# A change to a kernel

A Trainium2 kernel in raw Bass. Each change is traced through the code before it is run; then its result is given, and at the end why.

## The inputs

From the reference program:

~~~python
kernel_name = 'mk_sandwich_d1_jaxref_r8_1482c4'
_drawn_inputs = setup_inputs
def setup_inputs(seed: int=0):
    np.random.seed(seed)
    _w = jnp.asarray
    def _L0_attn_setup():
        import jax, jax.numpy as jnp
        import numpy as np
        B, N, E = (2, 256, 256)
        H, D = (16, 128)
        BASE = 10000.0
        def rope(t, offset=0):
            d = t.shape[-1]
            pos = jnp.arange(t.shape[1], dtype=jnp.float32) + offset
            inv = BASE ** (-jnp.arange(0, d, 2, dtype=jnp.float32) / d)
            ang = pos[:, None] * inv[None, :]
            cos = jnp.cos(ang)[None, :, None, :]
            sin = jnp.sin(ang)[None, :, None, :]
            t1, t2 = (t[..., :d // 2], t[..., d // 2:])
            return jnp.concatenate([t1 * cos - t2 * sin, t2 * cos + t1 * sin], axis=-1)
        key = jax.random.key(seed)
        ks = jax.random.split(key, 6)
        s = lambda k, shape, fan: jax.random.normal(k, shape, jnp.float32) / np.sqrt(fan)
        return {'x': jax.random.normal(ks[0], (B, N, E), jnp.float32), 'Wq': s(ks[1], (H * D, E), E), 'Wkv': s(ks[2], (2 * D, E), E), 'Wkvh': s(ks[3], (2 * H, E), E), 'Wg': s(ks[4], (2 * H, E), E), 'Wout': s(ks[5], (E, H * D), H * D)}
    _L0_attn_in = _L0_attn_setup()
    def _L0_ffn_setup():
        import jax, jax.numpy as jnp
        import numpy as np
        GROUP_SIZE = 64
        def ternary_quant(w_fp32, g=GROUP_SIZE):
            w = w_fp32.astype(jnp.bfloat16)
            w_g = w.reshape(-1, g)
            scale = jnp.clip(jnp.mean(jnp.abs(w_g), axis=-1, keepdims=True), 1e-08, None)
            q = jnp.clip(jnp.round(w_g / scale), -1, 1)
            w_hat = (q * scale).reshape(w.shape)
            return w + jax.lax.stop_gradient(w_hat - w)
        def rms_norm(x):
            eps = jnp.finfo(x.dtype).eps.astype(jnp.float32)
            xf = x.astype(jnp.float32)
            inv = jax.lax.rsqrt(jnp.mean(xf * xf, axis=-1, keepdims=True) + eps)
            return (xf * inv).astype(x.dtype)
        key = jax.random.key(seed)
        k1, k2, k3 = jax.random.split(key, 3)
        B, S, D = (2, 256, 256)
        H = 4 * D
        x = jax.random.normal(k1, (B, S, D), dtype=jnp.float32).astype(jnp.bfloat16)
        w_gate_up = jax.random.normal(k2, (2 * H, D), dtype=jnp.float32) * 0.02
        w_proj = jax.random.normal(k3, (D, H), dtype=jnp.float32) * 0.02
        return {'x': x, 'w_gate_up': w_gate_up, 'w_proj': w_proj}
    _L0_ffn_in = _L0_ffn_setup()
    _d = {'L0_attn_x': _L0_attn_in['x'], 'L0_attn_Wq': _L0_attn_in['Wq'], 'L0_attn_Wkv': _L0_attn_in['Wkv'], 'L0_attn_Wkvh': _L0_attn_in['Wkvh'], 'L0_attn_Wg': _L0_attn_in['Wg'], 'L0_attn_Wout': _L0_attn_in['Wout'], 'L0_ffn_w_gate_up': _L0_ffn_in['w_gate_up'], 'L0_ffn_w_proj': _L0_ffn_in['w_proj']}
    _x0 = _d['L0_attn_x']
    _d['L0_attn_x'] = jax.random.normal(jax.random.fold_in(jax.random.key(seed), 1), (16, 256, 256), dtype=_x0.dtype)
    del _x0
    return _d
def setup_inputs(seed=0):
    import zlib
    import numpy as np
    out = dict(_drawn_inputs(seed))
    spreads = {}
    factors = {}
    for name, (base, spread) in spreads.items():
        noise = np.random.default_rng([zlib.crc32(name.encode()), seed]).standard_normal(out[name].shape)
        drawn = base * np.exp(spread * noise) if base else spread * noise
        out[name] = jnp.asarray(drawn.astype(out[name].dtype))
    for name, factor in factors.items():
        out[name] = (out[name] * factor).astype(out[name].dtype)
    return out
~~~

## The kernel

This version passes the check below. Parts that the changes do not touch are left out, as marked.

~~~python
from contextlib import ExitStack
import numpy as np
import concourse.bass as bass
from concourse import mybir
F32 = mybir.dt.float32
F32R = mybir.dt.float32r
BF16 = mybir.dt.bfloat16
ACT = mybir.ActivationFunctionType
ALU = mybir.AluOpType
AX = mybir.AxisListType
P = 128
BATCH, N, E = 16, 256, 256
H, D = 16, 128
# ... lines 14 to 18 left out
NT = N // P
ET = E // P
TILES = BATCH * NT
HP = 2
PAIRS = H // HP
STEPS = BATCH * PAIRS
# ... lines 25 to 46 stand in the diff
CHUNKS = 6
# ... lines 48 to 52 left out
def sandwich_kernel(nc, x, wq, wkv, wkvh, wg, wout, wgu, wproj, rope, out):
    ctx = ExitStack()
    with ctx:
        def sb(name, shape, dt=F32):
            return ctx.enter_context(nc.sbuf_tensor(name, shape, dt))
        def sem(name):
            return ctx.enter_context(nc.semaphore(name))
# ... lines 60 to 65 left out
        whg_lo = sb("whg_lo", [P, ET, P], F32R)
        wo_hi = sb("wo_hi", [P, H, E], F32R)
        wo_lo = sb("wo_lo", [P, H, E], F32R)
# ... lines 69 to 92 stand in the diff
            n = int(np.prod(shape))
            a = arena[:, used[0]:used[0] + n]
            used[0] += n
            assert used[0] <= ARENA
            if len(shape) == 2:
                a = a.rearrange("p (a b) -> p a b", b=shape[1])
            return a
# ... lines 100 to 102 left out
        q_swap = [carve(HP, N) for _ in range(2)]
        kh_all = [carve(HP, N) for _ in range(4)]
        y_at = used[0]
# ... lines 106 to 112 stand in the diff
        k_cos, k_swap = carve(N), carve(N)
        gate_e = carve(N)
        v_flat = carve(N)
        coef = carve(N)
        k_turned = carve(N)
        kv_cum = [carve(N) for _ in range(2)]
        small = carve(128)
# ... lines 120 to 131 left out
        QF = 4
# ... lines 133 to 156 left out
        squares.append(carve(FT, N))
        res = [spare[:, i * NT * E:(i + 1) * NT * E].rearrange("p (t e) -> p t e", e=E) for i in range(2)]
        x2_hi, x2_lo = xt_hi, xt_lo
# ... lines 160 to 166 stand in the diff
        ln2_stat = small[:, 66:78].rearrange("p (t a) -> p t a", a=6)
        ln2_agg = small[:, 78:82].rearrange("p (t a) -> p t a", a=2)
        ln2_rstd = small[:, 82:84]
# ... lines 170 to 185 left out
        kh_dram = nc.dram_tensor("kh_rows", [BATCH, H, N], F32, kind="Internal").ap()
        psum = ctx.enter_context(nc.psum_tensor("psum", [P, 8, 512], F32))
# ... lines 188 to 197 stand in the diff
        zeroed = sem("zeroed")
        tables_in = sem("tables_in")
        x_first, x_second, x_half, x_rest = (sem(f"x_{k}") for k in ("first", "second", "half", "rest"))
        w_in = {k: sem(f"w_in_{k}") for k in ("q0", "q1", "kv", "hg", "o")}
        w_turned, w_hi_done, w_lo_done = sem("w_turned"), sem("w_hi_done"), sem("w_lo_done")
        ln1_stats, ln1_aggr, ln1_eps, ln1_inv, ln1_biased, ln1_done = (
            sem(f"ln1_{k}") for k in ("stats", "aggr", "eps", "inv", "biased", "done"))
        xt_turned, xt_hi_done, xt_lo_done = sem("xt_turned"), sem("xt_hi_done"), sem("xt_lo_done")
        x_moved = sem("x_moved")
        kg_ready, k_swapped, k_cos_done, k_sin_done, k_ready = (
# ... lines 208 to 215 stand in the diff
            sem(k) for k in ("y_copied", "ln2_stats", "ln2_aggr", "ln2_eps", "ln2_inv", "ln2_biased"))
        ln2_done, x1_done = sem("ln2_done"), sem("x1_done")
        ln1_neg, ln2_neg = sem("ln1_neg"), sem("ln2_neg")
        last_lo_done = sem("last_lo_done")
        q_ready, q_swapped, q_cosined, q_sined, q_roped = (
# ... lines 221 to 230 stand in the diff
                                     "turned", "copied"))
        wgu_placed, wpr_placed = sem("wgu_placed"), sem("wpr_placed")
        x2_stats, x2_aggr, x2_eps, x2_neg, x2_inv, x2_biased, x2_norm, x2_turned, x2_hi_done, x2_lo_done = (
            sem(f"x2_{k}") for k in ("stats", "aggr", "eps", "neg", "inv", "biased", "norm", "turned", "hi_done",
# ... lines 235 to 245 left out
        def at_least(eng, s, value):
            if not (isinstance(value, int) and value <= 0):
                eng.wait_ge(s, value)
        def pair_at(g0, s, lag):
            g = g0 + (s - lag)
            if isinstance(g0, int) and not 0 <= g < STEPS:
                return None
            return g, (s - lag) % PAIRS, s < lag
        def front_at(g0, s, stage):
            if g0 == 0 and FIRST.get(stage) == s:
                return PAIRS
            if g0 + 2 * PAIRS < STEPS and AHEAD.get(stage) == s:
                return g0 + 2 * PAIRS
            if 0 < g0 and g0 + PAIRS < STEPS and FRONT.get(stage) == s:
                return g0 + PAIRS
# ... lines 261 to 266 left out
        def head_count(g, j):
            return g * HP + (j + 1)
# ... lines 269 to 274 left out
        def chunks_done(c0, of=1):
# ... lines 276 to 312 left out
        FIRST_BANK = S_BANK[1]
# ... lines 314 to 335 left out
        def _(sp):
# ... lines 337 to 358 left out
            def spread_kh(g0, p):
# ... lines 360 to 366 left out
                elif is_first(g, -1):
# ... lines 368 to 373 stand in the diff
                    sp.dma_start(moved[b * 32:(b + 1) * 32, :].rearrange("q (a g) -> q a g", a=4),
                                 flat[:, b * P:(b + 1) * P]).then_inc(landed, 16)
            def batch(g0, par, steps):
                for s in range(steps):
# ... lines 378 to 414 left out
                    if c0 is not None:
# ... lines 416 to 421 stand in the diff
            sp.dma_start(X[:, 2 * NT:half, :], tile_rows[:, 2 * NT:half, :]).then_inc(x_half, 16)
# ... lines 423 to 437 left out
        def _(pool):
# ... lines 439 to 442 left out
            nc.gpsimd.memset(mask[:, :], 0.0).then_inc(zeroed, 1)
            nc.gpsimd.memset(minus_one, -1.0).then_inc(zeroed, 1)
            pool.wait_ge(zeroed, 6)
            for m in (ident, ident_bf):
# ... lines 447 to 454 stand in the diff
                    at_least(pool, ln1_done, c0)
                    nc.gpsimd.tensor_tensor(ln1_rstd, ln1_agg[:, :, 1], eps[:, 0:1].to_broadcast([P, NT]), ALU.add)\
                        .then_inc(ln1_eps, PAIRS)
                    nc.gpsimd.tensor_tensor(ln1_minus, ln1_agg[:, :, 0], minus_one, ALU.mult).then_inc(ln1_neg, PAIRS)
# ... lines 459 to 462 left out
                nc.gpsimd.tensor_tensor(ln1_bias, ln1_minus, ln1_rstd, ALU.mult).then_inc(ln1_biased, PAIRS)
# ... lines 464 to 470 stand in the diff
                nc.gpsimd.tensor_tensor(ln2_rstd, ln2_rstd, minus_half[:, 0:NT], ALU.pow).then_inc(ln2_inv, PAIRS)
                pool.wait_ge(ln2_inv, c0 + PAIRS)
                pool.wait_ge(ln2_neg, c0 + PAIRS)
                nc.gpsimd.tensor_tensor(ln2_bias, ln2_minus, ln2_rstd, ALU.mult).then_inc(ln2_biased, PAIRS)
# ... lines 475 to 478 left out
            def queries_sin(g0, s):
                at = pair_at(g0, s, LAG["rope"])
                if at:
                    g, p, _ = at
                    swap, spread = q_swap[p % 2], sinq.unsqueeze(1).to_broadcast([P, HP, N])
                    pool.wait_ge(q_swapped, g + 1)
                    nc.gpsimd.tensor_tensor(swap, swap, spread, ALU.mult).then_inc(q_sined, 1)
            def queries_add(g0, s):
                at = pair_at(g0, s, LAG["rope"])
                if at:
                    g, p, _ = at
                    pool.wait_ge(q_sined, g + 1)
                    pool.wait_ge(q_cosined, g + 1)
                    at_least(pool, s_ready, (g - 2) * HP + HP)
# ... lines 493 to 502 stand in the diff
                        pool.wait_ge(k_scaled, 1)
                    nc.gpsimd.tensor_tensor(k_head[p % 2], keys[par].unsqueeze(1).to_broadcast([P, HP, N]), kh_all[p % 4],
                                            ALU.mult).then_inc(k_scaled, 1)
            def normalise(g0, s):
# ... lines 507 to 516 stand in the diff
                    pool.wait_ge(wt_summed, chunks_done(c0))
                    nc.gpsimd.tensor_scalar(w_scale, w_sums, 1.0 / GROUP, 1e-8, ALU.mult, ALU.max).then_inc(wt_scaled, ROUND)
                    nc.gpsimd.tensor_scalar(w_half, w_sums, 0.5 / GROUP, 0.5e-8, ALU.mult, ALU.max)\
# ... lines 520 to 598 left out
            def batch(g0, par, steps):
                for s in range(steps):
# ... lines 601 to 612 left out
                    c0 = front_at(g0, s, "invert")
                    if c0 is not None:
                        invert_x(c0)
# ... lines 616 to 624 stand in the diff
                    weights_scale(g0, s)
                    place_down(g0, s)
                    if first_unit_at(g0, s, "invert"):
# ... lines 628 to 637 left out
        def _(pe):
            def three_passes(o, pairs_hi_lo, start=True, stop=True, skip=False):
                passes = [ab for ah, al, bh, bl in pairs_hi_lo for ab in ((ah, bh), (ah, bl), (al, bh))]
                for i, (a, b) in enumerate(passes):
                    last = nc.tensor.matmul(o, a, b, start=start and i == 0, stop=stop and i == len(passes) - 1,
                                            skip_group_check=skip)
                return last
# ... lines 645 to 721 left out
            def turn_values(c0, par):
                pe.wait_ge(v_taken, c0 - PAIRS)
                for t in range(NT):
                    last = nc.tensor.transpose(F_BANK[:, N + t * 2 * H:N + (t + 1) * 2 * H],
                                               kv_cum[par][0:2 * H, t * P:(t + 1) * P], ident[0:2 * H, 0:2 * H])
                last.then_inc(vh_turned, PAIRS)
                for t in range(NT):
                    last = nc.tensor.transpose(F_BANK[:, t * D:(t + 1) * D], v_flat[:, t * P:(t + 1) * P], ident[:, :])
# ... lines 730 to 736 stand in the diff
                last.then_inc(vh_turned, PAIRS)
            def spread_first():
                pe.wait_ge(cum_done, PAIRS)
                for j in range(HP):
                    last = nc.tensor.matmul(S_BANK[0][:, j * N:(j + 1) * N], ident[0:2 * H, j:j + 1].to_broadcast([2 * H, P]),
                                            kv_cum[0][0:2 * H, :], start=True, stop=True, skip_group_check=True)
                last.then_inc(kh_spread, 1)
            def project(g0, par, s):
                at = pair_at(g0, s, LAG["project"])
                if at:
# ... lines 747 to 752 left out
                    for j in range(HP):
                        h = p * HP + j
                        last = three_passes(Q_BANK[:, j * N:(j + 1) * N],
# ... lines 756 to 758 left out
            def score(g0, par, s):
                at = pair_at(g0, s, LAG["score"])
                if at:
                    g, p, _ = at
                    q, kt = q_rot[p % 2], k_head[p % 2]
# ... lines 764 to 774 stand in the diff
            def turn(g0, par, s):
# ... lines 776 to 806 stand in the diff
                    g, p, back = at
                    pe.wait_ge(o_lo_done, g + 1)
# ... lines 809 to 821 left out
            def weights_turn(g0, s):
                c0 = chunk_at(g0, s, "turn")
                if c0 is not None:
# ... lines 825 to 827 left out
                    for a in range(FF // P):
                        last = nc.tensor.transpose(b[:, a * P:(a + 1) * P], w_tern[:, a * P:(a + 1) * P], ident_bf[:, :])
                    last.then_inc(wt_turned, ROUND)
            def up(u, i, c):
                if c == 0:
                    pe.wait_ge(x2_lo_done, u + 1)
                if u == 0 and c == 0:
                    pe.wait_ge(q_swapped, STEPS)
# ... lines 836 to 842 stand in the diff
                    at_least(pe, gone, u * (FT // FC) + (c - 1))
                    for j in range(FC):
                        col = half * FF + (c * FC + j) * P
                        parts = [(k, part[i]) for k in range(ET) for part in (x2_hi, x2_lo)]
                        for n, (k, part) in enumerate(parts):
                            last = nc.tensor.matmul(bank[c % 2 * 2 + half][:, j * N:(j + 1) * N], wgu_t[:, k, col:col + P],
                                                    part[:, k, :], start=n == 0 and j == 0, stop=n == len(parts) - 1,
                                                    skip_group_check=True)
# ... lines 851 to 916 left out
            def batch(g0, par, steps):
                for s in range(steps):
# ... lines 919 to 959 left out
                    if first_unit_at(g0, s, "turn"):
                        turn_x2(0, 0)
                    project_out(g0, par, s)
# ... lines 963 to 969 stand in the diff
            turn_weight(1)
            keep_busy(F_BANK, 3)
# ... lines 972 to 977 left out
        def _(act):
# ... lines 979 to 1012 left out
            def swap_first_keys():
                act.wait_ge(k_sin_done, PAIRS)
                nc.scalar.activation(k_swap[0:D // 2, :], k_turned[D // 2:D, :], ACT.Copy).then_inc(k_swapped, 16)
                nc.scalar.activation(k_swap[D // 2:D, :], k_turned[0:D // 2, :], ACT.Copy).then_inc(k_swapped, 16)
            def gates(c0):
# ... lines 1018 to 1029 stand in the diff
                nc.scalar.activation(v_flat, F_BANK[:, 0:N], ACT.Copy).then_inc(v_taken, PAIRS)
            def copy_y(c0):
                act.wait_ge(y_added, c0 + PAIRS)
                act.wait_ge(ln2_done, c0 + PAIRS)
                nc.scalar.activation(y_sb.rearrange("p t e -> p (t e)"), Y_BANK, ACT.Copy).then_inc(y_copied, PAIRS)
            def swap(g0, s):
                at = pair_at(g0, s, LAG["swap"])
                if at:
                    g, p, _ = at
# ... lines 1039 to 1042 left out
                    nc.scalar.activation(flat[0:half, :], Q_BANK[half:D, :], ACT.Copy)
                    nc.scalar.activation(flat[half:D, :], Q_BANK[0:half, :], ACT.Copy).then_inc(q_swapped, 1)
            def exponent(g0, s):
# ... lines 1046 to 1058 stand in the diff
                at = pair_at(g0, s, LAG["turn"])
                if at:
                    g, p, back = at
                    vh = vh_col[par ^ back]
                    at_least(act, o_ready, g - 1)
                    if p == 0:
# ... lines 1065 to 1074 stand in the diff
                    g, p, _ = at
                    act.wait_ge(o_ready, g + 1)
                    at_least(act, y_added, g - 1)
                    nc.scalar.activation(o_hi[p % 2].rearrange("p h n -> p (h n)"), O_BANK, ACT.Copy).then_inc(o_hi_done, 1)
# ... lines 1079 to 1156 left out
            def batch(g0, par, steps):
                for s in range(steps):
# ... lines 1159 to 1166 left out
                    c0 = front_at(g0, s, "gates")
                    if c0 is not None:
                        gates(c0)
# ... lines 1170 to 1178 stand in the diff
                    if g0 == STEPS:
                        split_o(g0, s)
                    swap(g0, s)
# ... lines 1182 to 1203 left out
                    if first_unit_at(g0, s, "up"):
                        activate(0, 0, 0)
# ... lines 1206 to 1212 stand in the diff
# ... lines 1213 to 1223 left out
        def _(dve):
# ... lines 1225 to 1246 left out
                    nc.vector.bn_aggr(ln1_agg[:, t, :], ln1_stat[:, t, :]).then_inc(ln1_aggr, PAIRS // NT)
# ... lines 1248 to 1254 stand in the diff
            def split_x(c0, par):
                dve.wait_ge(xt_hi_done, c0 + PAIRS)
                nc.vector.tensor_tensor(xt_lo[par][:, :, :].rearrange("p k n -> p (k n)"), F_BANK if c0 else FIRST_BANK,
# ... lines 1258 to 1290 left out
            def sum_kv(c0, par):
                dve.wait_ge(kvw_done, c0 + PAIRS)
                at_least(dve, kh_stored, c0 * (16 // PAIRS) - 16)
# ... lines 1294 to 1308 stand in the diff
            def stats_y(c0):
# ... lines 1310 to 1316 left out
            def scale_first():
                dve.wait_ge(kh_spread, 1)
# ... lines 1319 to 1324 stand in the diff
                    g, p, _ = at
                    dve.wait_ge(q_ready, g + 1)
                    at_least(dve, q_roped, g - 1)
                    nc.vector.tensor_tensor(q_cos[p % 2], heads(Q_BANK, N), cosq.unsqueeze(1).to_broadcast([P, HP, N]),
                                            ALU.mult).then_inc(q_cosined, 1)
            def maxima(g0, s, j):
# ... lines 1331 to 1344 stand in the diff
                at = pair_at(g0, s, LAG["softmax"])
# ... lines 1346 to 1365 stand in the diff
                    g, p, _ = at
                    dve.wait_ge(o_hi_done, g + 1)
# ... lines 1368 to 1527 left out
            def batch(g0, par, steps):
# ... lines 1529 to 1534 stand in the diff
                    weights_sign(g0, s)
# ... lines 1536 to 1573 left out
                        weigh_kv(c0)
# ... lines 1575 to 1583 stand in the diff
                    weights_above(g0, s)
# ... lines 1585 to 1587 left out
                    if g0 < STEPS:
# ... lines 1589 to 1607 stand in the diff
                            weight_lo(i)
# ... lines 1609 to 1640 left out
    cos, sin = np.cos(ang), np.sin(ang)
# ... lines 1642 to 1655 left out
~~~

## The check

Each version is built for the chip and then run in the instruction-level simulator with its race detector on. The run must end, and the outputs must be finite and agree with the reference within bounds. A version can fail by a data race, a semaphore race, a deadlock, NaN or inf, wrong values, a read of memory that it has not written, or a refusal by the build. The simulator fills memory that was never written with NaN and refuses most reads of bytes that still belong to an earlier tile.

## Change 1, to the kernel above

~~~diff
--- before.py
+++ after.py
@@ -25,22 +25,22 @@
 FT = FF // P
 MASKED = -1e30
 ARENA = 15360
-LAG = dict(project=0, cos=0, swap=0, key=0, rope=1, score=1, softmax=2, turn=3, value=4, out=5)
+LAG = dict(project=0, cos=0, swap=0, key=0, rope=1, score=1, softmax=2, turn=4, value=5, out=6)
 DRAIN = LAG["out"] + 3
 VH_STEP = 1
 FRONT = dict(move=-1, turn=0, split=0, split_lo=1, keys=1, gates=2, gates_one=2, key_cos=3, key_swap=3, key_rope=4,
-             decay_a=3, decay_b=4, coef=5, weigh=5, sum=5, store=6, made=5, taken=5, turned=6, values_hi=7, values_lo=7, vh=7)
+             decay_a=3, decay_b=4, coef=5, weigh=5, sum=5, store=6, made=5, taken=5, turned=6, values_copy=7, vh=7)
 AHEAD = dict(stats_a=3, stats_b=4, invert=5, norm_a=6, norm_b=6, move=7)
 FIRST = dict(stats_a=0, stats_b=0, invert=0, norm_a=1, norm_b=1, turn=2, split=2, split_lo=3, keys=3, gates=4,
              gates_one=4, key_cos=5, key_swap=5, key_rope=6, decay_a=5, decay_b=6, coef=6, weigh=6, sum=6,
-             store=6, values=6, values_hi=7, values_lo=7, vh_late=7)
-TAIL = dict(copy=5, stats=7, invert=9, norm_a=11, norm_b=12, add=14)
-TAIL_LAST = dict(copy=5, stats=6, invert=6, norm_a=7, norm_b=7, add=7)
+             store=6, values=6, values_copy=7, vh_late=7)
+TAIL = dict(copy=6, stats=8, invert=10, norm_a=12, norm_b=13, add=15)
+TAIL_LAST = dict(copy=6, stats=7, invert=7, norm_a=8, norm_b=8, add=8)
 FLAG = dict(stats=0, norm=1, turn=1, up=2, sum=3, down=3, z=3, out=4)
 FDRAIN = FLAG["out"]
 FLEAD = 8
-UNIT0 = dict(stats=-4, invert=-3, norm_a=-2, norm_b=-1, turn=0, split=0, split_lo=1, up=PAIRS + 1, multiply=PAIRS + 2)
-FSTART = PAIRS + 1
+UNIT0 = dict(stats=-4, invert=-3, norm_a=-2, norm_b=-1, turn=0, split=0, split_lo=1, up=PAIRS + 2, multiply=PAIRS + 3)
+FSTART = PAIRS + 2
 FC = 2
 WSTEP = dict(cast=5, sum=6, scale=7, above=9, below=10, decide=14, sign=16, change=17, finish=18, turn=23, copy=23,
              store_chunk=23, next_load=13)
@@ -69,24 +69,26 @@
         tables = sb("tables", [P, 4, N])
         ident = sb("ident", [P, P])
         ident_bf = sb("ident_bf", [P, P], BF16)
-        mask = sb("mask", [P, HP * P])
+        mask = sb("mask", [P, 3 * P])
         ones = sb("ones", [P, 1])
         minus_half = sb("minus_half", [P, NT])
         eps = sb("eps", [P, 1])
         moved = sb("moved", [P, NT * E])
+        blocks = [sb(f"blocks{i}", [P, 4 * P]) for i in range(2)]
+        inverses = sb("inverses", [P, 64])
+        T_third = sb("T_third", [P, HP * 3 * P])
         cosq, sinq, cosk, sink = (tables[:, i, :] for i in range(4))
         xt_hi = [sb(f"xt_hi{i}", [P, ET, N], F32R) for i in range(2)]
         xt_lo = [sb(f"xt_lo{i}", [P, ET, N], F32R) for i in range(2)]
-        vals_hi = [sb(f"vals_hi{i}", [P, NT, D], F32R) for i in range(2)]
-        vals_lo = [sb(f"vals_lo{i}", [P, NT, D], F32R) for i in range(2)]
+        vals = [sb(f"vals{i}", [P, NT, D]) for i in range(2)]
         vh_col = [sb(f"vh_col{i}", [P, NT, 2 * H]) for i in range(2)]
         o_hi_all = sb("o_hi", [P, 2, HP, N], F32R)
         o_lo_all = sb("o_lo", [P, 2, HP, N], F32R)
         o_hi = [o_hi_all[:, i, :, :] for i in range(2)]
         o_lo = [o_lo_all[:, i, :, :] for i in range(2)]
         spare = sb("spare", [P, 2 * NT * E])
-        pt_split = sb("pt_split", [P, 2, 2, 6 * P], F32R)
-        pt_hi, pt_lo = ([pt_split[:, j, i, :] for i in range(2)] for j in range(2))
+        pt_all = sb("pt", [P, 2, 6 * P])
+        pt = [pt_all[:, i, :] for i in range(2)]
         arena = sb("arena", [P, ARENA])
         used = [0]
         def carve(*shape):
@@ -106,7 +108,7 @@
         y_sb = carve(NT, E)
         y_norm = carve(NT, E)
         T_at = used[0]
-        T = [carve(HP, 3 * P) for _ in range(2)]
+        T = [carve(HP * 3 * P) for _ in range(2)] + [T_third[:, :]]
         k_head = [carve(HP, N) for _ in range(2)]
         front_at_word = used[0]
         xn = carve(NT, E)
@@ -160,7 +162,7 @@
         ht_hi, ht_lo = ([w[:, i * FT:(i + 1) * FT, :] for i in range(2)] for w in (wo_hi, wo_lo))
         nmax = [small[:, 4 * i:4 * i + 4] for i in range(4)]
         rsum = [small[:, 16 + 4 * i:20 + 4 * i] for i in range(4)]
-        rinv = [small[:, 96 + 8 * i:104 + 8 * i] for i in range(4)]
+        rinv = [inverses[:, 16 * i:16 * i + 16] for i in range(4)]
         ln1_stat = small[:, 48:60].rearrange("p (t a) -> p t a", a=6)
         ln1_agg = small[:, 60:64].rearrange("p (t a) -> p t a", a=2)
         ln1_rstd = small[:, 64:66]
@@ -188,10 +190,13 @@
         bank = [psum[:, i, :] for i in range(8)]
         Q_BANK, O_BANK, Y_BANK, F_BANK = bank[0], bank[5], bank[6], bank[7]
         S_BANK, PT_BANK = bank[1:3], bank[3:5]
+        keys_bank = psum[:, 1:3, 3 * P:4 * P]
         Z_BANK = [bank[4], bank[6]]
         heads = lambda ap, n: ap.rearrange("p (h n) -> p h n", n=n)
         by_rows = lambda rows, t: rows.rearrange("p t e -> p (t e)").rearrange("p (b k t c) -> p t k b c", b=4, k=ET, t=NT)[:, t]
         by_blocks = lambda x_tile: x_tile.rearrange("p (k b c) -> p k b c", k=ET, b=4)
+        T_rows = lambda g, j: T[g % 3][:, 0:4 * P].rearrange("p (b j r) -> p b j r", j=HP, r=P // 2)[:, :, j, :]
+        T_early = lambda g, j: T[g % 3][:, (4 + j) * P:(5 + j) * P]
         moved_in = moved[:, :].rearrange("p (a g c) -> p g a c", a=4, c=P // 4)
         turned_out = F_BANK.rearrange("p (g q a) -> p g a q", a=4, q=P // 4)
         consts = sem("consts")
@@ -208,8 +213,8 @@
             sem(k) for k in ("kg_ready", "k_swapped", "k_cos_done", "k_sin_done", "k_ready"))
         gate_exp, gate_one, decay_done, coef_done, kvw_done, cum_done = (
             sem(k) for k in ("gate_exp", "gate_one", "decay_done", "coef_done", "kvw_done", "cum_done"))
-        v_ready, v_hi_done, v_lo_done, vh_turned, vh_copied = (
-            sem(k) for k in ("v_ready", "v_hi_done", "v_lo_done", "vh_turned", "vh_copied"))
+        v_ready, vals_done, vh_turned, vh_copied = (
+            sem(k) for k in ("v_ready", "vals_done", "vh_turned", "vh_copied"))
         v_made, v_taken = sem("v_made"), sem("v_taken")
         kh_stored, kh_spread = sem("kh_stored"), sem("kh_spread")
         y_copied, ln2_stats, ln2_aggr, ln2_eps, ln2_inv, ln2_biased = (
@@ -221,10 +226,10 @@
             sem(k) for k in ("q_ready", "q_swapped", "q_cosined", "q_sined", "q_roped"))
         kh_in = [sem(f"kh_in{i}") for i in range(4)]
         k_scaled = sem("k_scaled")
-        s_ready, s_max, p_exp, p_inv, p_ready = (
-            sem(k) for k in ("s_ready", "s_max", "p_exp", "p_inv", "p_ready"))
-        pt_ready, pt_hi_done, pt_lo_done, o_ready, o_hi_done, o_lo_done, y_added = (
-            sem(k) for k in ("pt_ready", "pt_hi_done", "pt_lo_done", "o_ready", "o_hi_done", "o_lo_done", "y_added"))
+        s_ready, s_max, p_exp, p_inv, p_ready, p_exchanged, pt_filled = (
+            sem(k) for k in ("s_ready", "s_max", "p_exp", "p_inv", "p_ready", "p_exchanged", "pt_filled"))
+        pt_ready, pt_done, o_ready, o_hi_done, o_lo_done, y_added = (
+            sem(k) for k in ("pt_ready", "pt_done", "o_ready", "o_hi_done", "o_lo_done", "y_added"))
         wt_rows, wt_in, wt_stored, wt_back = (sem(f"wt_{k}") for k in ("rows", "in", "stored", "back"))
         wt_cast, wt_summed, wt_scaled, wt_above, wt_compared, wt_decided, wt_signed, wt_changed, wt_done, wt_turned, wt_copied = (
             sem(f"wt_{k}") for k in ("cast", "summed", "scaled", "above", "compared", "decided", "signed", "changed", "done",
@@ -368,6 +373,15 @@
                     sp.wait_ge(kh_stored, 16)
                 sp.dma_start(kh_all[p % 4], row.rearrange("(h n) -> h n", n=N).partition_broadcast(P))\
                   .then_inc(kh_in[p % 4], 16)
+            def exchange(g0, s):
+                at = pair_at(g0, s, LAG["softmax"])
+                if at:
+                    g = at[0]
+                    sp.wait_ge(p_ready, g + 1)
+                    at_least(sp, pt_filled, (g - 2) * HP + HP)
+                    for b in range(4):
+                        sp.dma_start(blocks[g % 2][b * 32:(b + 1) * 32, :].rearrange("q (a e) -> q a e", e=P),
+                                     T[g % 3][:, b * P:(b + 1) * P]).then_inc(p_exchanged, 16)
             def spread_blocks(rows, landed):
                 flat = rows.rearrange("p t e -> p (t e)")
                 for b in range(4):
@@ -416,6 +430,7 @@
                         rows = tern_flat[bass.ds(address(c0 * (P * FF // 2 // ROUND) - P * FF // 4), P * FF // 2)]
                         sp.wait_ge(wt_copied, chunks_done(c0) + ROUND)
                         sp.dma_start(rows.rearrange("(p f) -> p f", f=FF // 2), w_turned_bf).then_inc(wt_stored, 16)
+                    exchange(g0, s)
             store_kh(0, 0)
             for p in range(1, KH_LEAD + 2):
                 spread_kh(0, p)
@@ -447,8 +462,10 @@
                 nc.gpsimd.affine_select(out=m[:, :], in_=m[:, :], compare_op=ALU.not_equal, fill=1.0, base=0,
                                         pattern=[[-1, P]], channel_multiplier=1).then_inc(consts, 1)
             masked_fill = pool.to_reg(MASKED)
-            nc.gpsimd.affine_select(out=mask[:, P:2 * P], in_=mask[:, P:2 * P], compare_op=ALU.is_ge, fill=masked_fill, base=0,
-                                    pattern=[[-1, P]], channel_multiplier=1).then_inc(consts, 1)
+            late_mask = mask[:, 0:2 * P].rearrange("p (b m c) -> p b m c", b=4, m=NT)[:, :, 1, :]
+            for m, pattern in ((late_mask, [[-32, 4], [-1, 32]]), (mask[:, 2 * P:3 * P], [[-1, P]])):
+                nc.gpsimd.affine_select(out=m, in_=m, compare_op=ALU.is_ge, fill=masked_fill, base=0, pattern=pattern,
+                                        channel_multiplier=1).then_inc(consts, 1)
             def invert_x(c0):
                 if c0 <= PAIRS:
                     pool.wait_ge(ln1_aggr, c0 + PAIRS)
@@ -464,7 +481,6 @@
             def key_rope(c0, par):
                 pool.wait_ge(k_swapped, (c0 + PAIRS) * 32 // PAIRS)
                 pool.wait_ge(k_cos_done, c0 + PAIRS)
-                at_least(pool, k_scaled, c0 - PAIRS)
                 nc.gpsimd.tensor_tensor(keys[par], k_cos, k_swap, ALU.add).then_inc(k_ready, PAIRS)
             def invert_y(c0):
                 pool.wait_ge(ln2_eps, c0 + PAIRS)
@@ -493,10 +509,10 @@
                     nc.gpsimd.tensor_tensor(q_rot[p % 2], q_cos[p % 2], q_swap[p % 2], ALU.add).then_inc(q_roped, 1)
             def scale_keys(g0, par, s):
                 at = pair_at(g0, s, LAG["key"])
-                if at:
+                if at and at[0] < PAIRS:
                     g, p, _ = at
                     if p == 0:
-                        pool.wait_ge(k_ready, g0 + PAIRS)
+                        pool.wait_ge(k_ready, PAIRS)
                     pool.wait_ge(kh_in[p % 4], (g0 + p // 4 * 4) * 4 + 16)
                     at_least(pool, s_ready, (g - 2) * HP + HP)
                     if is_first(g0, g - 1):
@@ -507,10 +523,10 @@
                 at = pair_at(g0, s, LAG["softmax"])
                 if at:
                     g, p, _ = at
-                    tb = T[p % 2].rearrange("p j (c m) -> p j c m", m=P)
-                    r = rinv[p % 4].rearrange("p (j c) -> p j c", j=HP)[:, :, 0:3]
+                    tb = heads(T[g % 3], P // 2)
                     pool.wait_ge(p_inv, g + 1)
-                    nc.gpsimd.tensor_tensor(tb, tb, r.unsqueeze(3).to_broadcast([P, HP, 3, P]), ALU.mult).then_inc(p_ready, 1)
+                    nc.gpsimd.tensor_tensor(tb, tb, rinv[p % 4][:, 0:12].unsqueeze(2).to_broadcast([P, 12, P // 2]), ALU.mult)\
+                        .then_inc(p_ready, 1)
             def weights_scale(g0, s):
                 c0 = chunk_at(g0, s, "scale")
                 if c0 is not None:
@@ -616,9 +632,6 @@
                     c0 = tail_at(g0, s, "invert")
                     if c0 is not None:
                         invert_y(c0)
-                    c0 = front_at(g0, s, "key_rope")
-                    if c0 is not None:
-                        key_rope(c0, 1 - par)
                     c0 = tail_at(g0, s, "add")
                     if c0 is not None:
                         residual(c0)
@@ -730,7 +743,7 @@
                 last.then_inc(v_ready, PAIRS)
             def turn_vh(c0, par):
                 pe.wait_ge(cum_done, c0 + PAIRS)
-                pe.wait_ge(v_lo_done, c0 + PAIRS)
+                pe.wait_ge(vals_done, c0 + PAIRS)
                 for t in range(NT):
                     last = nc.tensor.transpose(F_BANK[:, t * 2 * H:(t + 1) * 2 * H], kv_cum[par][0:2 * H, t * P:(t + 1) * P],
                                                ident[0:2 * H, 0:2 * H])
@@ -764,11 +777,12 @@
                     pe.wait_ge(q_roped, g + 1)
                     pe.wait_ge(k_scaled, g + 1)
                     if is_first(g0, g):
-                        pe.wait_ge(v_lo_done, PAIRS)
+                        pe.wait_ge(vals_done, PAIRS)
                     for j in range(HP):
                         sj = S_BANK[j]
                         at_least(pe, s_max, head_count(g - 1, j))
-                        nc.tensor.matmul(sj[:, 0:2 * P], q[:, j, P:N], kt[:, j, :], start=True, stop=True,
+                        by_blocks = kt[:, j, :].rearrange("p (m b c) -> p b m c", m=NT, b=4)
+                        nc.tensor.matmul(sj[:, 0:2 * P], q[:, j, P:N], by_blocks, start=True, stop=True,
                                          skip_group_check=True)
                         nc.tensor.matmul(sj[:, 2 * P:3 * P], q[:, j, 0:P], kt[:, j, 0:P], start=False, stop=True,
                                          skip_group_check=True).then_inc(s_ready, 1)
@@ -776,31 +790,27 @@
                 at = pair_at(g0, s, LAG["turn"])
                 if at:
                     g, p, _ = at
-                    tb = T[p % 2]
                     if isinstance(g0, int) and g == 0:
                         pe.wait_ge(w_lo_done, max(last_turn[3], last_turn[4]))
                     pe.wait_ge(p_ready, g + 1)
                     for j in range(HP):
-                        b = PT_BANK[j]
-                        at_least(pe, pt_lo_done, head_count(g - 1, j))
-                        nc.tensor.transpose(b[:, 0:P], tb[:, j, 2 * P:3 * P], ident[:, :])
-                        nc.tensor.transpose(b[:, P:2 * P], tb[:, j, 0:P], ident[:, :])
-                        nc.tensor.transpose(b[:, 2 * P:3 * P], tb[:, j, P:2 * P], ident[:, :]).then_inc(pt_ready, 1)
+                        at_least(pe, pt_done, head_count(g - 1, j))
+                        nc.tensor.transpose(PT_BANK[j][:, 0:P], T_early(g, j), ident[:, :]).then_inc(pt_ready, 1)
             def value(g0, par, s):
                 at = pair_at(g0, s, LAG["value"])
                 if at:
                     g, p, back = at
-                    vh, vl, ph, pl = vals_hi[par ^ back], vals_lo[par ^ back], pt_hi[p % 2], pt_lo[p % 2]
-                    pe.wait_ge(pt_lo_done, head_count(g, HP - 1))
+                    v, pv = vals[par ^ back], pt[p % 2]
+                    pe.wait_ge(pt_done, head_count(g, HP - 1))
                     if p == 0:
-                        pe.wait_ge(v_lo_done, (g0 - PAIRS if back else g0) + PAIRS)
+                        pe.wait_ge(vals_done, (g0 - PAIRS if back else g0) + PAIRS)
                     if isinstance(g0, int) and g == 0:
                         pe.wait_ge(w_lo_done, last_turn[5])
                     at_least(pe, o_lo_done, g)
                     first, second = slice(0, 4 * P), slice(4 * P, 6 * P)
-                    three_passes(O_BANK, [(vh[:, 0, :], vl[:, 0, :], ph[:, first], pl[:, first])], stop=False, skip=True)
-                    three_passes(heads(O_BANK, N)[:, :, P:N], [(vh[:, 1, :], vl[:, 1, :], ph[:, second], pl[:, second])],
-                                 start=False, skip=True).then_inc(o_ready, 1)
+                    nc.tensor.matmul(O_BANK, v[:, 0, :], pv[:, first], start=True, stop=False, skip_group_check=True)
+                    nc.tensor.matmul(heads(O_BANK, N)[:, :, P:N], v[:, 1, :], pv[:, second], start=False, stop=True,
+                                     skip_group_check=True).then_inc(o_ready, 1)
             def project_out(g0, par, s):
                 at = pair_at(g0, s, LAG["out"])
                 if at:
@@ -836,7 +846,7 @@
                     pe.wait_ge(s_max, STEPS * HP)
                     pe.wait_ge(wgu_placed, CHUNKS - ET - 1)
                 if u == 0 and c == 1:
-                    pe.wait_ge(pt_lo_done, STEPS * HP)
+                    pe.wait_ge(pt_done, STEPS * HP)
                     pe.wait_ge(wgu_placed, CHUNKS - ET)
                     pe.wait_ge(wpr_placed, ET)
                 for half, gone in enumerate((gate_silu, h_ready)):
@@ -963,7 +973,7 @@
                     if first_unit_at(g0, s, "up"):
                         up(0, 0, 0)
                     early_unit_step(g0, s, step)
-            pe.wait_ge(consts, 3)
+            pe.wait_ge(consts, 2)
             keep_busy(F_BANK, 9)
             turn_weight(0)
             keep_busy(F_BANK, 2)
@@ -1018,12 +1028,12 @@
                 act.wait_ge(kg_ready, c0 + PAIRS)
                 nc.scalar.activation(F_BANK[2 * H:4 * H, N:2 * N], F_BANK[2 * H:4 * H, N:2 * N], ACT.Exp, scale=-1.0)\
                     .then_inc(gate_exp, PAIRS)
-            def values_hi(c0, par):
+            def values_copy(c0, par):
                 act.wait_ge(v_ready, c0 + PAIRS)
                 at_least(act, o_ready, c0 - PAIRS)
-                nc.scalar.activation(vals_hi[par][:, :, :].rearrange("p t d -> p (t d)"),
+                nc.scalar.activation(vals[par][:, :, :].rearrange("p t d -> p (t d)"),
                                      (F_BANK if c0 else FIRST_BANK)[:, 0:N], ACT.Copy)\
-                    .then_inc(v_hi_done, PAIRS)
+                    .then_inc(vals_done, PAIRS)
             def take_values(c0):
                 act.wait_ge(v_made, c0 - PAIRS)
                 at_least(act, v_ready, c0)
@@ -1046,13 +1056,13 @@
                 at = pair_at(g0, s, LAG["softmax"])
                 if at:
                     g, p, _ = at
-                    tb = T[p % 2]
                     at_least(act, p_inv, g - 3)
                     for j in range(HP):
                         act.wait_ge(s_max, head_count(g, j))
-                        nc.scalar.activation(tb[:, j, 0:2 * P], tb[:, j, 0:2 * P], ACT.Exp, scale=-1.0,
+                        late, early = T_rows(g, j), T_early(g, j)
+                        nc.scalar.activation(late, late, ACT.Exp, scale=-1.0,
                                              bias=nmax[p % 4][:, 2 * j:2 * j + 1], accum_out=rsum[p % 4][:, 2 * j:2 * j + 1])
-                        nc.scalar.activation(tb[:, j, 2 * P:3 * P], tb[:, j, 2 * P:3 * P], ACT.Exp, scale=-1.0,
+                        nc.scalar.activation(early, early, ACT.Exp, scale=-1.0,
                                              bias=nmax[p % 4][:, 2 * j + 1:2 * j + 2],
                                              accum_out=rsum[p % 4][:, 2 * j + 1:2 * j + 2]).then_inc(p_exp, 1)
             def split_pt(g0, par, s):
@@ -1065,10 +1075,10 @@
                         act.wait_ge(vh_copied, (g0 - PAIRS if back else g0) + PAIRS)
                     for j in range(HP):
                         h, b = H + p * HP + j, PT_BANK[j]
-                        act.wait_ge(pt_ready, head_count(g, j))
-                        nc.scalar.activation(pt_hi[p % 2][:, j * N:(j + 1) * N], b[:, 0:N], ACT.Copy, scale=vh[:, 0, h:h + 1])
-                        nc.scalar.activation(pt_hi[p % 2][:, HP * N + j * P:HP * N + (j + 1) * P], b[:, N:N + P], ACT.Copy,
-                                             scale=vh[:, 1, h:h + 1]).then_inc(pt_hi_done, 1)
+                        act.wait_ge(pt_filled, head_count(g, j))
+                        nc.scalar.activation(pt[p % 2][:, j * N:(j + 1) * N], b[:, 0:N], ACT.Copy, scale=vh[:, 0, h:h + 1])
+                        nc.scalar.activation(pt[p % 2][:, HP * N + j * P:HP * N + (j + 1) * P], b[:, N:N + P], ACT.Copy,
+                                             scale=vh[:, 1, h:h + 1]).then_inc(pt_done, 1)
             def split_o(g0, s):
                 at = pair_at(g0, s, LAG["value"])
                 if at:
@@ -1170,9 +1180,9 @@
                     c0 = tail_at(g0, s, "copy")
                     if c0 is not None:
                         copy_y(c0)
-                    c0 = front_at(g0, s, "values_hi")
-                    if c0 is not None:
-                        values_hi(c0, 1 - par)
+                    c0 = front_at(g0, s, "values_copy")
+                    if c0 is not None:
+                        values_copy(c0, 1 - par)
                     if g0 < STEPS:
                         split_o(g0, s)
                     split_pt(g0, par, s)
@@ -1206,7 +1216,7 @@
                     early_unit_step(g0, s, step)
                     if is_first(g0, s):
                         weight_hi(3)
-                        values_hi(0, 0)
+                        values_copy(0, 0)
                     if is_first(g0, s) or is_first(g0, s - 1):
                         for i in later_turns(g0, s):
                             weight_hi(i)
@@ -1248,7 +1258,7 @@
             def turn_x(c0):
                 dve.wait_ge(x_moved, (c0 // PAIRS - 1) * 64)
                 dve.wait_ge(vh_copied, c0)
-                dve.wait_ge(v_lo_done, c0)
+                dve.wait_ge(vals_done, c0)
                 if chunks_turned(c0):
                     dve.wait_ge(wt_copied, ROUND + ROUND * chunks_turned(c0))
                 nc.vector.transpose(turned_out, moved_in).then_inc(xt_turned, PAIRS)
@@ -1294,15 +1304,10 @@
                 nc.vector.tensor_tensor_scan(kv_cum[par][rows, :], ones[rows, :].to_broadcast([2 * H, N]), F_BANK[rows, N:2 * N],
                                              0.0, ALU.mult, ALU.add)\
                     .then_inc(cum_done, PAIRS)
-            def values_lo(c0, par):
-                dve.wait_ge(v_hi_done, c0 + PAIRS)
-                nc.vector.tensor_tensor(vals_lo[par][:, :, :].rearrange("p t d -> p (t d)"), (F_BANK if c0 else FIRST_BANK)[:, 0:N],
-                                        vals_hi[par][:, :, :].rearrange("p t d -> p (t d)").bitcast(F32), ALU.subtract)\
-                    .then_inc(v_lo_done, PAIRS)
             def copy_vh(c0, par):
                 dve.wait_ge(vh_turned, c0 + PAIRS)
-                dve.wait_ge(v_hi_done, c0 + PAIRS)
-                at_least(dve, pt_hi_done, (c0 - PAIRS) * HP)
+                dve.wait_ge(vals_done, c0 + PAIRS)
+                at_least(dve, pt_done, (c0 - PAIRS) * HP)
                 first = N if c0 > PAIRS else 0
                 nc.vector.tensor_copy(vh_col[par][:, :, :].rearrange("p t h -> p (t h)"), F_BANK[:, first:first + NT * 2 * H])\
                     .then_inc(vh_copied, PAIRS)
@@ -1319,6 +1324,23 @@
                 dve.wait_ge(k_ready, PAIRS)
                 nc.vector.tensor_tensor(k_head[0], keys[0].unsqueeze(1).to_broadcast([P, HP, N]), heads(S_BANK[0], N), ALU.mult)\
                     .then_inc(k_scaled, 1)
+            def load_keys(g0):
+                dve.wait_ge(k_swapped, (g0 + PAIRS) * 32 // PAIRS)
+                dve.wait_ge(k_cos_done, g0 + PAIRS)
+                dve.wait_ge(k_scaled, g0)
+                dve.wait_ge(s_ready, g0 * HP)
+                nc.vector.tensor_tensor(keys_bank, k_cos.rearrange("p (a n) -> p a n", a=2),
+                                        k_swap.rearrange("p (a n) -> p a n", a=2), ALU.add).then_inc(k_ready, PAIRS)
+            def scale_keys(g0, s):
+                at = pair_at(g0, s, LAG["key"])
+                if at:
+                    g, p, _ = at
+                    dve.wait_ge(k_ready, g0 + PAIRS)
+                    dve.wait_ge(kh_in[p % 4], (g0 + p // 4 * 4) * 4 + 16)
+                    dve.wait_ge(s_ready, (g - 1) * HP + HP)
+                    nc.vector.tensor_tensor(k_head[p % 2].rearrange("p j (a n) -> p j a n", a=2),
+                                            keys_bank.unsqueeze(1).to_broadcast([P, HP, 2, P]),
+                                            kh_all[p % 4].rearrange("p j (a n) -> p j a n", a=2), ALU.mult).then_inc(k_scaled, 1)
             def queries_cos(g0, s):
                 at = pair_at(g0, s, LAG["cos"])
                 if at:
@@ -1331,14 +1353,16 @@
                 at = pair_at(g0, s, LAG["score"])
                 if at:
                     g, p, _ = at
-                    tb = T[p % 2]
                     if j == 0:
-                        at_least(dve, pt_ready, (g - 2) * HP + HP)
+                        at_least(dve, pt_ready, (g - 3) * HP + HP)
+                        at_least(dve, p_exchanged, (g - 3) * 64 + 64)
+                    if g == 0 and j == 0:
+                        dve.wait_ge(consts, 4)
                     dve.wait_ge(s_ready, head_count(g, j))
                     nc.vector.memset(gate_mark[:, j:j + 1], 0.0)
-                    nc.vector.tensor_tensor_reduce(tb[:, j, 0:2 * P], S_BANK[j][:, 0:2 * P], mask[:, :], -1.0, -MASKED,
+                    nc.vector.tensor_tensor_reduce(T_rows(g, j), S_BANK[j][:, 0:2 * P], mask[:, 0:2 * P], -1.0, -MASKED,
                                                    ALU.add, ALU.min, nmax[p % 4][:, 2 * j:2 * j + 1])
-                    nc.vector.tensor_tensor_reduce(tb[:, j, 2 * P:3 * P], S_BANK[j][:, 2 * P:3 * P], mask[:, P:2 * P], -1.0,
+                    nc.vector.tensor_tensor_reduce(T_early(g, j), S_BANK[j][:, 2 * P:3 * P], mask[:, 2 * P:3 * P], -1.0,
                                                    -MASKED, ALU.add, ALU.min, nmax[p % 4][:, 2 * j + 1:2 * j + 2])\
                         .then_inc(s_max, 1)
             def invert_sums(g0, s):
@@ -1346,20 +1370,21 @@
                 if at:
                     g, p, _ = at
                     dve.wait_ge(p_exp, head_count(g, HP - 1))
-                    nc.vector.reciprocal(heads(rinv[p % 4], 2), rsum[p % 4].unsqueeze(2).to_broadcast([P, 2 * HP, 2]))\
-                        .then_inc(p_inv, 1)
-            def split_pt(g0, par, s, j):
+                    sums, made = rsum[p % 4].rearrange("p (j t) -> p t j", t=NT), rinv[p % 4]
+                    nc.vector.reciprocal(made[:, 0:8].rearrange("p (b j) -> p b j", j=HP),
+                                         sums[:, 0, :].unsqueeze(1).to_broadcast([P, 4, HP]))
+                    nc.vector.reciprocal(made[:, 8:12].rearrange("p (j h) -> p j h", j=HP),
+                                         sums[:, 1, :].unsqueeze(2).to_broadcast([P, HP, 2])).then_inc(p_inv, 1)
+            def fill_pt(g0, s):
                 at = pair_at(g0, s, LAG["turn"])
                 if at:
-                    g, p, back = at
-                    vh, h, b = vh_col[par ^ back], H + p * HP + j, PT_BANK[j]
-                    dve.wait_ge(pt_hi_done, head_count(g, j))
-                    at_least(dve, o_ready, g - 1)
-                    for t, (o, i) in enumerate(((slice(j * N, (j + 1) * N), slice(0, N)),
-                                                (slice(HP * N + j * P, HP * N + (j + 1) * P), slice(N, N + P)))):
-                        last = nc.vector.scalar_tensor_tensor(pt_lo[p % 2][:, o], b[:, i], vh[:, t, h:h + 1],
-                                                              pt_hi[p % 2][:, o].bitcast(F32), ALU.mult, ALU.subtract)
-                    last.then_inc(pt_lo_done, 1)
+                    g, p, _ = at
+                    dve.wait_ge(p_exchanged, g * 64 + 64)
+                    for j in range(HP):
+                        dve.wait_ge(pt_ready, head_count(g, j))
+                        nc.vector.transpose(PT_BANK[j][:, P:3 * P].rearrange("p (m q a) -> p m a q", m=NT, a=4),
+                                            blocks[g % 2][:, :].rearrange("p (a j m c) -> p j m a c", j=HP, m=NT, c=32)[:, j])\
+                          .then_inc(pt_filled, 1)
             def split_o(g0, s):
                 at = pair_at(g0, s, LAG["value"])
                 if at:
@@ -1529,6 +1554,7 @@
                 if isinstance(g0, int) and g0 == 0:
                     dve.wait_ge(x_second, 16)
                 for s in range(steps):
+                    fill_pt(g0, s)
                     weights_sum(g0, s)
                     weights_below(g0, s)
                     weights_decide(g0, s)
@@ -1575,9 +1601,6 @@
                     c0 = front_at(g0, s, "sum")
                     if c0 is not None:
                         sum_kv(c0, 1 - par)
-                    c0 = front_at(g0, s, "values_lo")
-                    if c0 is not None:
-                        values_lo(c0, 1 - par)
                     c0 = front_at(g0, s, "vh")
                     if c0 is not None:
                         copy_vh(c0, 1 - par)
@@ -1589,19 +1612,20 @@
                         split_o(g0, s)
                     if not (is_first(g0, s) or is_first(g0, s - 2) or is_first(g0, s - 3)):
                         queries_cos(g0, s)
-                    for j in range(HP):
-                        split_pt(g0, par, s, j)
                     if g0 == STEPS:
                         split_o(g0, s)
                     for j in range(HP):
                         maxima(g0, s, j)
+                    if 0 < g0 < STEPS:
+                        if s == 0:
+                            load_keys(g0)
+                        scale_keys(g0, s)
                     if is_first(g0, s - VH_STEP):
                         copy_vh(0, 0)
                     c0 = front_at(g0, s, "vh_late")
                     if c0 is not None:
                         copy_vh(c0, 1 - par)
                     if is_first(g0, s):
-                        values_lo(0, 0)
                         weight_lo(LATER)
                     elif is_first(g0, s - 1):
                         for i in range(LATER + 1, LATER_STEPS[2]):
~~~

### Trace

1. The hunks in order.
 - Constants: turn/value/out lags go from 3/4/5 to 4/5/6; TAIL, UNIT0 and FSTART move by one.
 - Buffers: `mask` [P,384]; new `blocks`, `inverses`, `T_third`; `vals` and `pt` are single F32 copies; `T` has three slots.
 - `rinv`; `keys_bank` (columns 384-511 of banks 1 and 2); `T_rows`, `T_early`.
 - Semaphores `vals_done`, `p_exchanged`, `pt_filled`, `pt_done`.
 - SP: `exchange`, last in each step.
 - Pool: two mask selects, no `key_rope` in batches, `scale_keys` only for g<8, `normalise` over 12 groups of 64.
 - PE: block-ordered keys, one transpose per head, two fp32 value matmuls, `consts` 2.
 - ACT: `values_copy`, exponent and `split_pt` changed.
 - DVE: `load_keys`, `scale_keys`, `maxima`, two reciprocals, `fill_pt`.

2. Space. Removed per partition: two `vals` tensors of 1024 B (2048) and 24576-byte `pt_split` counted as 2·2·768·4 = 12288, now 6144, saving 6144. Added: mask 512, blocks 4096, inverses 256, T_third 3072, in all 7936 against 8192. It shrinks by 256 B.

3. Does the block permutation give the right P transposed? Scores land as (b m c). `T_rows` stores block b, head j at b·128 + j·64 with (m c) inside. The DMA puts query 4q+a at partition 32b+q, word a·128 + j·64 + m·32 + c. `fill_pt` reads m, a, c and writes m, a, q, so partition 32b+c holds key m·128+32b+c against query 4q+a. Columns 128-255 are m=0 and 256-383 are m=1, the old layout. The [128,128] to [32,4,128] copy has the form of `spread_blocks`. Values are right.

4. Mask: m=1 tests p - 32b - c >= 0, which is key <= query in block order; m=0 stays zero from the memset. `consts` totals 2+2 = 4, and DVE waits for 4 before g=0. PE needs only the two identities, the first two increments.

5. Inverses: `made[0:8]` is (b j), matching words 0-511; `made[8:12]` is (j h), matching the early halves. All 12·64 = 768 words are covered. `rinv[p % 4]` steps by 16 in 64 words.

6. Keys in PSUM. `scale_keys` on DVE for g=8 waits `s_ready` 8·2 = 16, so PE has finished writing scores 0..7 into banks 1 and 2, and `score(8)` waits `k_scaled` 9. PE and DVE never meet in these banks. `start=True` clears bits, not bytes, so columns 384-511 survive (the Trainium skill, "PSUM — Partial Sum Buffer"). `load_keys` waits `k_scaled` 8 and writes the region before `scale_keys` reads it under `k_ready` 16. First-batch keys still come from SBUF. Closed, also at g=127.

7. Does DVE now wait for a score that needs its own later work? `scale_keys(g)` needs `score(g-1)`, and `maxima(g-1)` just above it needs the same. No new cycle.

8. PT banks: PE transpose raises `pt_ready`; DVE fill waits it; ACT waits `pt_filled`; PE waits `pt_done` of g-1. The chain is complete for each bank. `value` reads `pt` after `pt_done`; both operands are F32 with an fp32 output.

9. `T[g % 3]` and `blocks[g % 2]` index Python lists by g, where older code used p. Whether g is an int in every batch, or a type with a usable remainder, rests on the loop drivers, which are left out. No verdict from it.

10. Slots of T: `maxima(g)` waits `pt_ready` (g-2)·2 for the early part and `p_exchanged` (g-2)·64 for the DMA reads. For g=3 that is 2 and 64. The addresses are guarded if the count means what it says.

11. Does it? Each exchange is four DMAs of 16 on the single semaphore `p_exchanged`. `fill_pt(g)` waits `g * 64 + 64`. Can exchange g+1 be issued while exchange g is in flight? Its waits are `p_ready` g+2 and `pt_filled` ((g+1)-2)·2+2 = 2g, meaning fills 0..g-1.
 - Take g=5. Exchange 6 needs `p_ready` 7 and `pt_filled` 10, the fill of pair 4, which proves exchange 4.
 - `p_ready` 7 comes from `normalise(6)` after `invert_sums(6)`, at DVE step 8. `fill_pt(5)`, the first DVE wait for exchange 5 (384), is at step 9.
 - `maxima(6)` waits only (6-3)·64+64 = 256, exchange 3; `maxima(7)` at step 8 waits 320, exchange 4. ACT and Pool never wait on `p_exchanged`.
 - A `k_scaled` from DVE step 8 would prove no more than exchange 4.
 So none of the printed waits orders exchange 5's completion before exchange 6's issue.

12. Does sharing the SP queue order them? The Trainium skill, "DMA: Bandwidth & Descriptors", says completion is not FIFO per issuing engine, and that two DMAs in flight on one semaphore let the later one's early increments fill the count. With 320 reached, exchange 5 may supply 48 and exchange 6 another 16: `wait_ge(p_exchanged, 384)` passes while a block of `blocks[1]` is unwritten. The passing code spreads its overlapping `kh_in` loads over four semaphores.

13. First trips: exchange 0 needs `p_ready` 1; exchange 1 needs `p_ready` 2 and `pt_filled` 0, which is skipped. `fill_pt(0)` waits 64, and exchange 1 may already be adding. The same holds in the middle and up to g=126. It follows that `maxima(g)`'s wait on exchange g-3 is weakened too, and `blocks` is then read without a sound order.

14. Remaining places. `values_copy` waits `o_ready` c0-8, and value lag 5 ends the old batch's use before stage 7. `copy_vh` waits `pt_done`. The PE order around `turn`, against the earlier place of `fill_pt` on DVE, is partly left out; no cycle shows in the printed lines.

15. Weighing: layout, mask, keys bank and space close. List indices by g stay open for unseen lines. The fault on printed lines is the wait on `p_exchanged`, which different increments can meet from the first pair on. The data race on `blocks` is its consequence, so the semaphore race is the forecast for the first report.

Verdict before the run: it fails with a semaphore race (chance of passing: 27 in 100).

### Result

The version failed with a semaphore race.

~~~text
SemaphoreRace: DVE (I-15345) waits for semaphore $170 p_exchanged >= 64, which can be met by SP (I-73) (incremented it to 16), SP (I-74) (incremented it to 32), SP (I-75) (incremented it to 48), SP (I-76) (incremented it to 64) and also by SP (I-74) (incremented it to 32), SP (I-75) (incremented it to 48), SP (I-76) (incremented it to 64), SP (I-81) (incremented it to 80): on hardware the wait may pass after either.
~~~

## Trying a fix

Step 13 names this first case of steps 11 and 12: DVE's `fill_pt(0)` wait for 64 on `p_exchanged`. SP I-73 to I-76 are exchange 0, and I-81, reaching 80, is exchange 1. Overlapping exchanges need separate counters, one for each `blocks` slot.

~~~diff
--- before.py
+++ after.py
@@ -227,6 +227,7 @@
         kh_in = [sem(f"kh_in{i}") for i in range(4)]
         k_scaled = sem("k_scaled")
-        s_ready, s_max, p_exp, p_inv, p_ready, p_exchanged, pt_filled = (
-            sem(k) for k in ("s_ready", "s_max", "p_exp", "p_inv", "p_ready", "p_exchanged", "pt_filled"))
+        s_ready, s_max, p_exp, p_inv, p_ready, pt_filled = (
+            sem(k) for k in ("s_ready", "s_max", "p_exp", "p_inv", "p_ready", "pt_filled"))
+        p_exchanged = [sem(f"p_exchanged{i}") for i in range(2)]
         pt_ready, pt_done, o_ready, o_hi_done, o_lo_done, y_added = (
             sem(k) for k in ("pt_ready", "pt_done", "o_ready", "o_hi_done", "o_lo_done", "y_added"))
@@ -382,5 +383,5 @@
                     for b in range(4):
                         sp.dma_start(blocks[g % 2][b * 32:(b + 1) * 32, :].rearrange("q (a e) -> q a e", e=P),
-                                     T[g % 3][:, b * P:(b + 1) * P]).then_inc(p_exchanged, 16)
+                                     T[g % 3][:, b * P:(b + 1) * P]).then_inc(p_exchanged[g % 2], 16)
             def spread_blocks(rows, landed):
                 flat = rows.rearrange("p t e -> p (t e)")
@@ -1356,5 +1357,5 @@
                     if j == 0:
                         at_least(dve, pt_ready, (g - 3) * HP + HP)
-                        at_least(dve, p_exchanged, (g - 3) * 64 + 64)
+                        at_least(dve, p_exchanged[(g - 3) % 2], (g - 3) // 2 * 64 + 64)
                     if g == 0 and j == 0:
                         dve.wait_ge(consts, 4)
@@ -1380,5 +1381,5 @@
                 if at:
                     g, p, _ = at
-                    dve.wait_ge(p_exchanged, g * 64 + 64)
+                    dve.wait_ge(p_exchanged[g % 2], g // 2 * 64 + 64)
                     for j in range(HP):
                         dve.wait_ge(pt_ready, head_count(g, j))
~~~

Exchange g+2 waits for both fills of pair g, so its increments follow `fill_pt(g)`'s wait on the same parity. The wait in `maxima` is covered too: later increments follow those it counts. Pairs 0 to 2 give counts of at most zero there and skip it. One semaphore is added after others were removed. Left-out reuse of T's words or a second hidden race remains the main risk, so a pass is only moderately likely. Chance of passing: 66 in 100.

The patched version passed the check.

The run confirms that one semaphore per parity, with the counts `g // 2 * 64 + 64` and `(g - 3) // 2 * 64 + 64`, passes in the simulator; the patched version was not run on a chip. The patch cures the fault. It adds no wait, so exchanges g and g+1 may still overlap, and nothing of the change is given up. The two waits were not tested apart.

## Why change 1 failed

The rule that decides the case is in the Trainium skill, "DMA: Bandwidth & Descriptors": completion is not FIFO per issuing engine, and DMAs that can be in flight together need separate semaphores unless the wait counts all of them. The four DMAs of one exchange may share one, because each wait counts all four. Two exchanges that can be in flight together may not when a wait counts only the earlier one. Exchanges g and g+2 may share one, as in the patched version, because the later is issued after the earlier has landed.

Before the change these lines had no DMA to order: PE transposed P straight from `T` into `PT_BANK`, under `p_ready` and `pt_ready`.

A chip would be exposed too: `nc.vector.transpose` could read a part of `blocks[g % 2]` that has not landed. How often is not known.

The trace in hindsight. Steps 11 to 13 decided it; step 13's first trip is the pair in the message.

Step 2 is false in "24576-byte `pt_split`": the tensor was 2·2·768·4 = 12288 B. The total uses 12288, so the 256 B shrinkage stands.

Step 9 left the type of g to unlisted loop drivers. The results settle that doubt: the program was built with the `g % 3` and `g % 2` indices and ran, and the patched version keeps them and passes. Step 14 also rested partly on left-out lines, and the pass shows no deadlock in the simulator. What steps 3 to 6 say of layout, mask, inverses and keys bank also holds in the patched version. The wait in `maxima` that step 13 calls weakened is kept there and made sound by the semaphore per parity.

To carry over. When a change adds DMAs that share one semaphore across pipeline steps, check whether the next group's issue waits on anything that proves the previous group landed. If it does not, and a wait counts only the earlier group, two buffers do not help while both groups raise one count: give groups that can overlap separate semaphores.
